# A change to a kernel

A Trainium2 kernel in raw Bass. Each change is traced through the code before it is run; then its result is given, and at the end why.

## The inputs

From the reference program:

~~~python
kernel_name = 'mk_recurrent_d1_jaxref_r8_281d79'
~~~

The reference program's inputs, by name, type and shape:

~~~text
L0_attn_x: float32 [16, 256, 128]
L0_attn_Wq: float32 [128, 128]
L0_attn_Aq: float32 [128, 8]
L0_attn_Bq: float32 [8, 128]
L0_attn_Wk: float32 [128, 128]
L0_attn_Ak: float32 [128, 8]
L0_attn_Bk: float32 [8, 128]
L0_attn_Wv: float32 [128, 128]
L0_attn_Av: float32 [128, 8]
L0_attn_Bv: float32 [8, 128]
L0_attn_Wp: float32 [128, 128]
L0_ffn_W1: float32 [8, 128, 512]
L0_ffn_b1: float32 [8, 512]
L0_ffn_W2: float32 [8, 512, 128]
L0_ffn_b2: float32 [8, 128]
L0_ffn_Wr: float32 [128, 8]
L0_ffn_br: float32 [8]
~~~

## The kernel

This version passes the check below. Parts that the changes do not touch are left out, as marked.

~~~python
from contextlib import ExitStack
import numpy as np
import concourse.bass as bass
import concourse.mybir as mybir
F32 = mybir.dt.float32
BF16 = mybir.dt.bfloat16
I32 = mybir.dt.int32
U32 = mybir.dt.uint32
ALU = mybir.AluOpType
ACT = mybir.ActivationFunctionType
AX = mybir.AxisListType
P = 128
NB, T, D = 16, 256, 128
NT = NB * T // P
H, DH = 16, 8
NP = H // 2
BLK = 64
NBLK = T // BLK
RANK = 8
LORA_SCALE = 16 / RANK
E, HID = 8, 512
NC_H = HID // P
WE = HID + NC_H * D + NC_H
WB = WE + 2 * NC_H
SLOT_TILES = (NB * T + E * (P - 1)) // P
EPS = 1e-5
LN_GROUPS = (slice(0, NT // 4), slice(NT // 4, NT))
NEG = -1e30
PLACES_Q = (slice(0, 3), slice(3, 6, 2), slice(4, 5))
PLACES_K = (slice(2, 5), slice(0, 6, 5), slice(1, 2))
TERMS = 6
CONST_ROW = 48
MAX_ROW = 54
LOADS = 4
UNITS = ([(3, (p, p + 1)) for p in range(0, NP, 2)] + [(2, (p, p + 1)) for p in range(0, NP, 2)]
         + [(1, tuple(range(p, p + 4))) for p in (0, 4)] + [(0, tuple(range(NP)))])
NU = len(UNITS)
PV_AFTER = {1: (0, 1), 3: (2, 3), 5: (4, 5), 7: (6, 7), 8: (8,), 9: (9,), 10: (10,)}
NPV = len(PV_AFTER)
XT_G = 4
XT_GROUPS = -(-SLOT_TILES // XT_G)
XS_CHUNKS = ((0, 4), (4, 16), (16, SLOT_TILES))
TURNS = SLOT_TILES // 3
EXPERTS_AFTER, GATE_STEP, GATE_TILES = 4, 5, 3
GATE_CHUNKS = {GATE_STEP + c: (GATE_TILES * c, GATE_TILES * (c + 1)) for c in range(8)} | {14: (24, 28), 15: (28, 32)}
GATE_STEPS = list(GATE_CHUNKS)
GATE_OF = {n: c for c, (n0, n1) in enumerate(GATE_CHUNKS.values()) for n in range(n0, n1)}
RESIDUAL_STEP = [max(b + 2, GATE_STEPS[GATE_OF[2 * b + 1]]) for b in range(NB)]
XS_CHUNKS = ((0, 4), (4, 16), (16, SLOT_TILES))
TURNS = SLOT_TILES // 3
EXPERTS_AFTER, GATE_STEP, CHUNKS = 4, 5, 8
RESIDUALS = {5: (0, 1), 6: (2, 3), 7: (4, 5), 8: (6,), 9: (7,), 10: (8,), 11: (9,), 12: (10,), 13: (11,), 14: (12,), 15: (13,), 16: (14, 15)}
def program(nc, x, w_dense, lora, br, w_experts, const_f32, const_bf16, q_const_rows, k_const_rows, out):
    x_tiles = x.rearrange("b (j p) d -> p (b j) d", p=P)
    out_tiles = out.rearrange("b (j p) d -> p (b j) d", p=P)
    qk_dram = nc.dram_tensor("qk_parts", [NB, 2, TERMS, P, T], BF16).ap()
    xs_dram = nc.dram_tensor("sorted_rows", [SLOT_TILES * P, D], F32).ap()
    y_dram = nc.dram_tensor("expert_rows", [SLOT_TILES * P, D], F32).ap()
    const_bf16, q_const_rows, k_const_rows = (a.bitcast(BF16) for a in (const_bf16, q_const_rows, k_const_rows))
    ctx = ExitStack()
    with ctx:
        def sb(name, shape, dt=F32):
            return ctx.enter_context(nc.sbuf_tensor(name, shape, dt))
        def sem(name):
            return ctx.enter_context(nc.semaphore(name))
        bank = [ctx.enter_context(nc.psum_tensor(f"bank{i}", [P, 512], F32)) for i in range(8)]
# ... lines 67 to 97 left out
        w_slots = sb("w_slots", [P, 3, WB])
# ... lines 99 to 101 left out
        parts = slots_flat[:, 4 * T:10 * T].bitcast(BF16).rearrange("p (r c s t) -> p r c s t", r=2, c=3, s=2)
# ... lines 103 to 110 left out
        tile_expert = sb("tile_expert", [1, SLOT_TILES], I32)
        q_plain_all, k_plain_all = sb("q_plain", [P, 2, NP, T], BF16), sb("k_plain", [P, 2, NP, T], BF16)
        q_plain, k_plain = ([a[:, r] for r in range(2)] for a in (q_plain_all, k_plain_all))
        q_diag_all, k_diag_all = sb("q_diag", [P, 2, NP, 2, T], BF16), sb("k_diag", [P, 2, NP, 2, T], BF16)
        q_diag, k_diag = ([a[:, r] for r in range(2)] for a in (q_diag_all, k_diag_all))
# ... lines 116 to 121 left out
        nmaxT = [sb(f"nmaxT{r}", [3 * NP, 2 * T], BF16) for r in range(2)]
# ... lines 123 to 126 left out
        w_all = sb("w_all", [P, E, WB])
# ... lines 128 to 130 left out
        y_slot = sb("y_slot", [P, 3, D])
# ... lines 132 to 144 left out
        S = {n: sem(n) for n in names}
        def wait(eng, name, value):
            if not isinstance(value, int) or value > 0:
                eng.wait_ge(S[name], value)
# ... lines 149 to 151 left out
        def attention_steps(body, eng, experts=None):
            body(0, 0, False)
            with eng.Fori(0, EXPERTS_AFTER // 2) as k:
                body(k * 2 + 1, 1, False)
                body(k * 2 + 2, 0, False)
            if experts:
                experts()
            with eng.Fori(EXPERTS_AFTER // 2, 6) as k:
                body(k * 2 + 1, 1, True)
                body(k * 2 + 2, 0, True)
            for i in (13, 14, 15):
                body(i, i % 2, i in GATE_CHUNKS)
        def has(i, low, high):
            return not isinstance(i, int) or low <= i <= high
        def projection_steps(turn, project, eng, between=None):
            turn(0, 0, True)
            turn(1, 1, True)
            project(0, 0, True)
            turn(2, 0, False)
            project(1, 1, True)
            if between:
                between()
            with eng.Fori(1, NB // 2 - 1) as k:
                turn(k * 2 + 1, 1, False)
                project(k * 2, 0, False)
                turn(k * 2 + 2, 0, False)
                project(k * 2 + 1, 1, False)
            turn(NB - 1, 1, False)
            project(NB - 2, 0, False)
            project(NB - 1, 1, False)
        def expert_steps(body, eng):
            for t in range(3):
                body(t, t)
            with eng.Fori(1, SLOT_TILES // 3) as k:
                for r in range(3):
                    body(k * 3 + r, r)
        block = ctx.enter_context(nc.Block())
        @block.sync
        def _(sp):
            for c in range(4):
                tiles = slice(c * NT // 4, (c + 1) * NT // 4)
                sp.dma_start(x_all[:, tiles, :], x_tiles[:, tiles, :]).then_inc(S[f"x_in{c}"], 16)
                if c == 1:
                    for dst, src in ((dense[:, :], w_dense), (lora_sb[:, :], lora), (cf[:, :], const_f32),
# ... lines 196 to 198 left out
            for a in range(2):
                rows = slice(64 * a + CONST_ROW, 64 * a + 64)
                for plain, diag, src in ((q_plain_all, q_diag_all, q_const_rows), (k_plain_all, k_diag_all, k_const_rows)):
                    both = src[a].unsqueeze(1).to_broadcast([16, 2, NP * T])
                    sp.dma_start(plain[rows].rearrange("x r p t -> x r (p t)"), both).then_inc(S["const_rows_in"], 16)
                    for r in range(2):
                        sp.dma_start(diag[rows, r, :, a], src[a].rearrange("x (p t) -> x p t", p=NP)).then_inc(S["const_rows_in"], 16)
            sp.wait_ge(S["zero_src"], 1)
            sp.dma_start(xs_dram.rearrange("(p r) d -> p r d", p=P),
                         zeros[:, :].unsqueeze(1).to_broadcast([P, SLOT_TILES, D])).then_inc(S["zeros_out"], 16)
            def store_parts(b, r):
                for part in range(3):
                    sp.wait_ge(S[f"part{part + 1}_done"], b + 1)
                    for s, places in enumerate((PLACES_Q, PLACES_K)):
                        dst = qk_dram[bass.ds(b, 1), s, places[part]].rearrange("o c p t -> p (o c) t")
                        copies = len(range(*places[part].indices(TERMS)))
                        sp.dma_start(dst, parts[:, r, part, s].unsqueeze(1).to_broadcast([P, copies, T])).then_inc(S[f"qk_out{r}"], 16)
            def load_stack(dst, diag, is_q, b, name):
                for a in range(2):
                    src = qk_dram[bass.ds(b, 1), 0 if is_q else 1, :, 64 * a:64 * a + 64].rearrange("o c x t -> (o c) x t")
                    rows = slice(64 * a, 64 * a + CONST_ROW)
                    if diag:
                        sp.dma_start(dst[rows, :, a], src).then_inc(S[name], 16)
                    else:
                        sp.dma_start(dst[rows].rearrange("r p t -> r (p t)"),
                                     src.rearrange("c (d p) t -> c d (p t)", p=NP)).then_inc(S[name], 16)
            def load_for_max(b, r):
                load_stack(q_diag[r], True, True, b, f"qd_ks_in{r}")
                load_stack(k_plain[r], False, False, b, f"qd_ks_in{r}")
            def load_for_probs(b, r):
                load_stack(q_plain[r], False, True, b, f"qs_kd_in{r}")
                load_stack(k_diag[r], True, False, b, f"qs_kd_in{r}")
            def load_max_rows(b, r):
                sp.wait_ge(S["nmaxT_done"], b + 1)
                for a in range(2):
                    rows = slice(64 * a + MAX_ROW, 64 * a + MAX_ROW + 3)
                    sp.dma_start(q_plain[r][rows], nmaxT[r][:, a * T:(a + 1) * T]).then_inc(S[f"max_in{r}"], 16)
            def load_expert(e):
                sp.dma_start(w_all[:, bass.ds(e, 1), 0:WE].rearrange("p o f -> p (o f)"),
                             w_experts[bass.ds(e, 1)].rearrange("o p f -> (o p) f")).then_inc(S["experts_in"], 16)
            def store_batches(k0, k1):
                with sp.Fori(k0, k1) as k:
                    for r in range(2):
                        store_parts(k * 2 + r, r)
                    load_expert(k)
            store_batches(0, NB // 4)
            sp.wait_ge(S["const_rows_in"], 16 * 12)
            for r in range(2):
                sp.wait_ge(S[f"qk_out{r}"], 96)
            load_for_max(0, 0)
            load_for_max(1, 1)
            load_for_probs(0, 0)
            store_batches(NB // 4, NB // 2)
            for r in range(2):
                sp.wait_ge(S[f"qk_out{r}"], 96 * NB // 2)
            load_max_rows(0, 0)
            load_for_max(2, 0)
            def store_out(b0, b1):
                sp.wait_ge(S["res_done"], b1)
                tiles = slice(2 * b0, 2 * b1)
                sp.dma_start(out_tiles[:, tiles, :], s_all[:, tiles, :]).then_inc(S["stored"], 16)
            def step(i, r, gate):
                if has(i, 0, 14):
                    wait(sp, "st_ps", i * NU)
                    load_for_probs(i + 1, 1 - r)
                if has(i, 0, 12):
                    sp.wait_ge(S["s_ps"], (i + 2) * NU)
                    load_for_max(i + 3, 1 - r)
                if has(i, 0, 14):
                    load_max_rows(i + 1, 1 - r)
                if isinstance(i, int) and i >= 13:
                    store_out(*{13: (0, 11), 14: (11, 12), 15: (12, 13)}[i])
            def experts():
                sp.wait_ge(S["scattered"], 16 * NT)
                sp.wait_ge(S["pv_ps"], (EXPERTS_AFTER + 1) * NPV)
                rows = xs_dram.rearrange("(t p) d -> p t d", p=P)
                for c, (t0, t1) in enumerate(XS_CHUNKS):
                    sp.dma_start(xs_all[:, t0:t1, :], rows[:, t0:t1, :]).then_inc(S[f"xs_in{c}"], 16)
            attention_steps(step, sp, experts)
            for b in (13, 14, 15):
                store_out(b, b + 1)
            sp.wait_ge(S["stored"], 6 * 16)
        @block.gpsimd
        def _(pool):
# ... lines 283 to 291 left out
            pool.wait_ge(S["vd_one"], 2)
            def keep(b, r, first):
                pool.wait_ge(S["xn_done"], 2 * b + 2)
                pool.wait_ge(S["vd_one"], 2)
                pool.tensor_copy(xn_all[:, bass.ds(b * 2, 2), :], xn_slot[:, r]).then_inc(S["xn_kept"], 1)
            def third_part(b, r, first):
                if not first:
                    pool.wait_ge(S[f"qk_out{r}"], (b - r) * 48)
                pool.wait_ge(S["part2_done"], b + 1)
                pool.tensor_tensor(parts[:, r, 2], rem[:, r].rearrange("p (s t) -> p s t", s=2), parts[:, r, 1], ALU.subtract).then_inc(S["part3_done"], 1)
            projection_steps(keep, third_part, pool)
            def spread_v(b, r):
# ... lines 304 to 321 left out
                                   c_bc[:, :].unsqueeze(1).to_broadcast([P, n1 - n0, D]), ALU.add).then_inc(S["fz"], 1)
            def gate_product(c):
                n0, n1 = GATE_CHUNKS[GATE_STEPS[c]]
                pool.wait_ge(S["fr"], 2 * (c + 1))
                pool.tensor_tensor(y_tok[:, n0:n1, :], y_tok[:, n0:n1, :],
                                   gate_e[GATE_STEPS[c] % 2][:, 0:(n1 - n0) * D].rearrange("p (j d) -> p j d", d=D), ALU.mult).then_inc(S["fg"], 1)
            def residual(b):
                tiles = slice(2 * b, 2 * b + 2)
                pool.wait_ge(S["s_done"], b + 1)
                pool.wait_ge(S["fg"], GATE_OF[2 * b + 1] + 1)
                pool.tensor_tensor(s_all[:, tiles, :], s_all[:, tiles, :], y_tok[:, tiles, :], ALU.mult).then_inc(S["fs"], 1)
                pool.wait_ge(S["fs"], b + 1)
                pool.tensor_tensor(s_all[:, tiles, :], s_all[:, tiles, :], x_all[:, tiles, :], ALU.add).then_inc(S["res_done"], 1)
# ... lines 335 to 363 left out
        def _(act):
# ... lines 365 to 369 left out
            def turn_x(b, r, first):
                act.wait_ge(S["xT_ps"], b + 1)
                if not first:
                    act.wait_ge(S["lg_ps"], b - 1)
                act.activation(xnT_slot[:, r, :], bank[r][:, 0:T], ACT.Copy).then_inc(S["xT_done"], 1)
            def evacuate(b, r, first):
                act.wait_ge(S["qk_ps"], b + 1)
                if not first:
                    act.wait_ge(S[f"qk_out{r}"], (b - r) * 48)
                act.activation(parts[:, r, 0], bank[2 + r][:, :].rearrange("p (s t) -> p s t", s=2), ACT.Copy).then_inc(S["part1_done"], 1)
                act.wait_ge(S["v_ps"], b + 1)
                act.activation(v_all[:, bass.ds(b, 1)].rearrange("p o n h d -> p (o n h d)"),
                               bank[4 + r][:, 0:T], ACT.Copy).then_inc(S["v_done"], 1)
                act.wait_ge(S["rem_done"], b + 1)
                act.activation(parts[:, r, 1], rem[:, r].rearrange("p (s t) -> p s t", s=2), ACT.Copy).then_inc(S["part2_done"], 1)
            projection_steps(turn_x, evacuate, act, lambda: deviation(1))
            def max_rows(b, r):
                act.wait_ge(S["mT_ps"], b + 1)
                if has(b, 2, 15):
                    act.wait_ge(S[f"max_in{r}"], (b - r) * 16)
                act.activation(nmaxT[r][:, :], bank[5][0:3 * NP, :], ACT.Copy).then_inc(S["nmaxT_done"], 1)
            def out_o2T(b):
                act.wait_ge(S["o2T_ps"], b + 1)
                act.activation(o2T[:, :], bank[7][:, 0:2 * P], ACT.Copy).then_inc(S["o2T_done"], 1)
            def out_s(b):
                act.wait_ge(S["s_out_ps"], b + 1)
                act.activation(s_all[:, bass.ds(b * 2, 2), :], bank[7][:, 2 * P:4 * P].rearrange("p (j d) -> p j d", d=D),
                               ACT.Copy).then_inc(S["s_done"], 1)
            max_rows(0, 0)
            act.wait_ge(S["experts_in"], 16 * E)
            act.activation(rb1[:, :, :], w_all[:, :, HID + NC_H * D:WE], ACT.Relu).then_inc(S["crelu"], 1)
            act.wait_ge(S["c_mm"], 1)
            act.activation(c_row[:, :], bank[4][0:1, 0:D], ACT.Copy).then_inc(S["c_row_done"], 1)
            act.wait_ge(S["c_bc_ps"], 1)
            act.activation(c_bc[:, :], bank[4][:, D:2 * D], ACT.Copy).then_inc(S["c_bc_done"], 1)
            def gate_exp(i, r):
                if isinstance(i, int):
                    (n0, n1), c = GATE_CHUNKS[i], GATE_STEPS.index(i)
                    tiles, width = slice(n0, n1), n1 - n0
                else:
                    c = i - GATE_STEP
                    tiles, width = bass.ds(c * GATE_TILES, GATE_TILES), GATE_TILES
                act.wait_ge(S["fz"], c + 1)
                act.wait_ge(S["y_done"], SLOT_TILES)
                act.activation(gate_e[r][:, 0:width * D].rearrange("p (j d) -> p j d", d=D), y_tok[:, tiles, :],
                               ACT.Exp, scale=-1.0).then_inc(S["fe"], 1)
            def step(i, r, gate):
                for u in range(NU):
                    n, pairs, ln_u = lens(u)
                    w = ln_u * len(pairs)
                    act.wait_ge(S["st_ps"], i * NU + u + 1)
                    wait(act, "pv_ps", i * NPV)
                    act.activation(probs[:, u, 0:w], bank[2 + (u + r) % 2][:, 0:w], ACT.Exp).then_inc(S["exp_done"], 1)
                    if has(i, 0, 14) and u == 4:
                        max_rows(i + 1, 1 - r)
                    if has(i, 1, 15):
                        if u == 7:
                            out_o2T(i - 1)
                        if u == 9:
                            out_s(i - 1)
                    if gate and u == 6:
                        gate_exp(i, r)
                act.wait_ge(S["pv_ps"], (i + 1) * NPV)
                wait(act, "otok_ps", i)
                act.activation(oT[:, :], bank[4][:, :], ACT.Copy).then_inc(S["oT_done"], 1)
            def experts():
                act.wait_ge(S["tile_expert_done"], 1)
                act.wait_ge(S["bias_done"], 2)
                def turn_xs(g):
                    n = min(XT_G, SLOT_TILES - g * XT_G)
                    act.wait_ge(S["xsT_ps"], g + 1)
                    act.activation(xs_all[:, g * XT_G:g * XT_G + n, :], bank[6 + g % 2][:, 0:n * P].rearrange("p (t d) -> p t d", d=D),
                                   ACT.Copy).then_inc(S["xsT_done"], 1)
                def copy_weights(t, r):
                    wait(act, "y_ps", t - 2)
                    e = act.value_load(tile_expert[0:1, bass.ds(t, 1)], min_val=0, max_val=E - 1)
                    act.activation(w_slot[r], w_all[:, bass.ds(e, 1), :].rearrange("p o f -> p (o f)"), ACT.Copy).then_inc(S["w_done"], 1)
                def keep_y(t, r, turn):
                    act.wait_ge(S["y_ps"], t + 1)
                    if not (isinstance(turn, int) and turn == 0):
                        act.wait_ge(S[f"y_out{r}"], turn * 16)
                    act.activation(y_slot[:, r, :], bank[3 + r][:, 0:D], ACT.Copy).then_inc(S["y_done"], 1)
                    act.wait_ge(S["y_done"], t + 1)
                    act.dma_start(y_dram[bass.ds(t * P, P), :], y_slot[:, r, :]).then_inc(S[f"y_out{r}"], 16)
                copy_weights(0, 0)
                turn_xs(0)
                copy_weights(1, 1)
                for g in range(1, XT_GROUPS):
                    turn_xs(g)
                for r in range(3):
                    copy_weights(r + 2, (r + 2) % 3)
                    keep_y(r, r, 0)
                with act.Fori(1, TURNS - 1) as k:
                    for r in range(3):
                        copy_weights(k * 3 + r + 2, (r + 2) % 3)
                        keep_y(k * 3 + r, r, k)
                copy_weights(SLOT_TILES - 1, 2)
                for r in range(3):
                    keep_y(SLOT_TILES - 3 + r, r, TURNS - 1)
            attention_steps(step, act, experts)
            out_o2T(NB - 1)
            out_s(NB - 1)
        @block.vector
        def _(dve):
            seq = [0]
            def then(ins):
                seq[0] += 1
                ins.then_inc(S["dve_seq"], 1)
                dve.wait_ge(S["dve_seq"], seq[0])
# ... lines 479 to 539 left out
            def choose():
                iota3 = iota8.unsqueeze(1).to_broadcast(shape)
                then(dve.tensor_reduce(r32[:, 0, :], lg, AX.X, ALU.max))
                then(dve.tensor_tensor(m3[0], lg, r32[:, 0, :].unsqueeze(2).to_broadcast(shape), ALU.is_equal))
                then(dve.scalar_tensor_tensor(m3[1], m3[0], -float(E), iota3, ALU.mult, ALU.add))
                then(dve.tensor_reduce(r32[:, 1, :], m3[1], AX.X, ALU.min))
                then(dve.tensor_scalar(r32[:, 1, :], r32[:, 1, :], float(E), None, ALU.add))
                then(dve.tensor_tensor(m3[0], iota3, r32[:, 1, :].unsqueeze(2).to_broadcast(shape), ALU.is_equal))
                dve.tensor_copy(onehot_b[:, :, :], m3[0]).then_inc(S["onehot_done"], 1)
            def place():
                dve.wait_ge(S["rank_ps"], 2)
                dve.memset(r32[:, 2, :], 0.0)
                then(dve.tensor_copy(m3[1], bank[7][:, NT * E:2 * NT * E].rearrange("p (n e) -> p n e", e=E)))
                for e in range(E):
                    last = dve.tensor_tensor_scan(m3[2][:, :, e], m3[1][:, :, e], r32[:, 2, :], 0.0, ALU.add, ALU.add)
                then(last)
                then(dve.tensor_scalar(r8[:, 0, :], m3[2][:, NT - 1, :], float(P - 1), None, ALU.add))
                then(dve.tensor_copy(r8i[:, 0, :], r8[:, 0, :]))
                then(dve.tensor_scalar(r8i[:, 1, :], r8i[:, 0, :], P.bit_length() - 1, None, ALU.arith_shift_right))
                then(dve.tensor_copy(r8[:, 1, :], r8i[:, 1, :]))
                then(dve.tensor_tensor_scan(r8[:, 2, :], r8[:, 1, :], r32[:, 2, 0:E], 0.0, ALU.add, ALU.add))
                then(dve.tensor_tensor(r8[:, 3, :], r8[:, 2, :], r8[:, 1, :], ALU.subtract))
                then(dve.tensor_scalar(r8[:, 4, :], r8[:, 3, :], float(P), None, ALU.mult))
                then(dve.tensor_tensor(m3[3], m3[2], m3[1], ALU.subtract))
                then(dve.tensor_tensor(m3[4], bank[7][:, 0:NT * E].rearrange("p (n e) -> p n e", e=E), m3[3], ALU.add))
                then(dve.tensor_tensor(m3[5], m3[4], r8[:, 4, :].unsqueeze(1).to_broadcast(shape), ALU.add))
                then(dve.tensor_tensor(m3[4], m3[5], m3[0], ALU.mult))
                then(dve.tensor_reduce(r32[:, 3, :], m3[4], AX.X, ALU.add))
                dve.tensor_copy(slot_of[:, :], r32[:, 3, :]).then_inc(S["slots_done"], 1)
                te_shape = [1, SLOT_TILES, E]
                then(dve.tensor_tensor(te_cmp[:, :, :], iota_tile.unsqueeze(2).to_broadcast(te_shape),
                                       r8[0:1, 2, :].unsqueeze(1).to_broadcast(te_shape), ALU.is_ge))
                then(dve.tensor_reduce(te_f[:, 0, :], te_cmp[:, :, :], AX.X, ALU.add))
                then(dve.tensor_scalar(te_f[:, 1, :], te_f[:, 0, :], float(E - 1), None, ALU.min))
                dve.tensor_copy(tile_expert[:, :], te_f[:, 1, :]).then_inc(S["tile_expert_done"], 1)
            def unit_max(b, r, u):
                n, pairs, ln_u = lens(u)
                dve.wait_ge(S["s_ps"], b * NU + u + 1)
                dve.tensor_reduce(row_max[r][:, n, pairs[0]:pairs[-1] + 1],
                                  bank[(u + r) % 2][:, 0:ln_u * len(pairs)].rearrange("p (c k) -> p c k", k=ln_u),
                                  AX.X, ALU.max).then_inc(S["max_done"], 1)
            def max_parts(b, r):
                dve.wait_ge(S["max_done"], (b + 1) * NU)
                if has(b, 2, 15):
                    dve.wait_ge(S["mT_ps"], b - 1)
                dve.tensor_scalar(nmax[r][:, :, 0, :], row_max[r][:, :, :], -1.0, None, ALU.mult).then_inc(S["nmax1"], 1)
                dve.wait_ge(S["nmax1"], b + 1)
                dve.scalar_tensor_tensor(nmax_rem[:, :, :], row_max[r][:, :, :], -1.0, nmax[r][:, :, 0, :],
                                         ALU.mult, ALU.subtract).then_inc(S["nmax_r"], 1)
                dve.wait_ge(S["nmax_r"], b + 1)
                dve.tensor_copy(nmax[r][:, :, 1, :], nmax_rem[:, :, :]).then_inc(S["nmax2"], 1)
                dve.wait_ge(S["nmax2"], b + 1)
                dve.tensor_tensor(nmax[r][:, :, 2, :], nmax_rem[:, :, :], nmax[r][:, :, 1, :], ALU.subtract).then_inc(S["nmax3"], 1)
            def divide(b):
                dve.wait_ge(S["otok_ps"], b + 1)
                ov = bank[6][:, :].rearrange("p (c k) -> p c k", k=16)
                wait(dve, "o2T_ps", b)
                dve.reciprocal(rz[:, :], ov[:, :, DH]).then_inc(S["rz_done"], 1)
                dve.wait_ge(S["rz_done"], b + 1)
                dve.tensor_tensor(o_tok[:, :, :].rearrange("p j (c d) -> p (j c) d", d=DH), ov[:, :, 0:DH],
                                  rz[:, :].unsqueeze(2).to_broadcast([P, 2 * H, DH]), ALU.mult).then_inc(S["otok_done"], 1)
            for b in range(2):
                for u in range(NU):
                    unit_max(b, b, u)
                max_parts(b, b)
            choose()
            dve.wait_ge(S["experts_in"], 16 * E)
            b1 = w_all[:, :, HID + NC_H * D:WE]
            dve.tensor_scalar(w_all[:, :, WE:WE + NC_H], b1, -1.0, None, ALU.mult).then_inc(S["bias_done"], 1)
            dve.tensor_scalar(w_all[:, :, WE + NC_H:WB], b1, 0.0, None, ALU.min).then_inc(S["bias_done"], 1)
            def gate_recip(i, r, u):
                c, n = (GATE_STEPS.index(i), GATE_CHUNKS[i][1] - GATE_CHUNKS[i][0]) if isinstance(i, int) else (i - GATE_STEP, GATE_TILES)
                e = gate_e[r][:, 0:n * D]
                if u == 7:
                    dve.wait_ge(S["fe"], c + 1)
                    dve.tensor_scalar(e, e, 1.0, None, ALU.add).then_inc(S["fd"], 1)
                    dve.wait_ge(S["fd"], c + 1)
                if u in (8, 10):
                    half = e[:, 0:n * D // 2] if u == 8 else e[:, n * D // 2:]
                    dve.reciprocal(half, half).then_inc(S["fr"], 1)
            def step(i, r, gate):
                for u in range(NU):
                    if has(i, 0, 13):
                        unit_max(i + 2, r, u)
                    if u == 3 and has(i, 1, 15):
                        divide(i - 1)
                    if gate:
                        gate_recip(i, r, u)
                if has(i, 0, 13):
                    max_parts(i + 2, r)
                if isinstance(i, int) and i == 0:
                    place()
            def relu(t, r):
                dve.wait_ge(S["h_ps"], t + 1)
                wait(dve, "y_ps", t - 2)
                for c in range(NC_H):
                    last = dve.tensor_scalar(hT[:, r, c, :], bank[r][:, c * P:(c + 1) * P], w_slot[r][:, WE + c:WE + c + 1],
                                             w_slot[r][:, WE + NC_H + c:WE + NC_H + c + 1], ALU.max, ALU.add)
                last.then_inc(S["h_done"], 1)
            attention_steps(step, dve, lambda: expert_steps(relu, dve))
            divide(NB - 1)
        @block.tensor
        def _(pe):
# ... lines 643 to 648 left out
            def turn(b, r, first):
                pe.wait_ge(S["xn_done"], 2 * b + 2)
                if not first:
                    pe.wait_ge(S["xT_done"], b - 1)
                for j in range(2):
                    last = pe.transpose(bank[r][:, j * P:(j + 1) * P], xn_slot[:, r, j, :], ident_f)
                last.then_inc(S["xT_ps"], 1)
            def project(b, r, first):
                pe.wait_ge(S["xT_done"], b + 1)
                if not first:
                    pe.wait_ge(S["rem_done"], b - 1)
                by_block = xnT_slot[:, r, :].rearrange("p (k i) -> p i k", k=NBLK)
                for n in range(2):
                    last = pe.matmul(bank[2 + r][:, n * T:(n + 1) * T], w_eff[:, n, :], by_block, start=(n == 0),
                                     stop=True, skip_group_check=True)
                last.then_inc(S["qk_ps"], 1)
                if not first:
                    pe.wait_ge(S["v_done"], b - 1)
                for n in range(NBLK):
                    for a in range(2):
                        last = pe.matmul(bank[4 + r][64 * a:64 * a + 64, n * BLK:(n + 1) * BLK], xnT_slot[:, r, n * BLK:(n + 1) * BLK],
                                         w_eff[:, 2, 64 * a:64 * a + 64], start=(n == 0), stop=True, skip_group_check=True)
                last.then_inc(S["v_ps"], 1)
                if not first:
                    pe.wait_ge(S["lg_done"], b - 1)
                for j in range(2):
                    last = pe.matmul(bank[6 + r][:, j * E:(j + 1) * E], xnT_slot[:, r, j * P:(j + 1) * P], wr_sb[:, :],
                                     start=(j == 0), stop=True, skip_group_check=True)
                last.then_inc(S["lg_ps"], 1)
# ... lines 678 to 690 left out
            def count():
                pe.wait_ge(S["onehot_done"], 1)
                oh = onehot_b[:, :, :].rearrange("p n e -> p (n e)")
                pe.matmul(bank[7][:, 0:NT * E], before_b, oh, start=True, stop=True, skip_group_check=True).then_inc(S["rank_ps"], 1)
                pe.matmul(bank[7][:, NT * E:2 * NT * E], ones_b, oh, start=True, stop=True, skip_group_check=True).then_inc(S["rank_ps"], 1)
            def blocks(columns, low, high):
                return columns.rearrange("p (i k) -> p i k", k=NBLK)[:, :, low:high]
            def max_scores(b, r, u):
                n, pairs, ln_u = lens(u)
                if u == 0:
                    pe.wait_ge(S[f"qd_ks_in{r}"], (b - r) * (LOADS * 8) + LOADS * 16)
                wait(pe, "max_done", b * NU + u - 1)
                ps = bank[(u + r) % 2]
                for c, p in enumerate(pairs):
                    pe.matmul(ps[:, c * ln_u:(c + 1) * ln_u], q_diag[r][:, p].rearrange("x h t -> x (h t)")[:, n::NBLK], blocks(k_plain[r][:, p, :], 0, n + 1),
                              start=(c == 0), stop=False, skip_group_check=True)
                pe.matmul(ps[:, 0:ln_u * len(pairs)].rearrange("p (c k) -> p c k", k=ln_u)[:, :, n::n + 1], ident_b,
                          mask_qk.unsqueeze(1).to_broadcast([P, len(pairs), BLK]), start=False, stop=True,
                          skip_group_check=True).then_inc(S["s_ps"], 1)
# ... lines 710 to 723 left out
            def values(b, r, u):
                if u == 1:
                    pe.wait_ge(S["vdiag_done"], b + 1)
                    wait(pe, "oT_done", b)
                pe.wait_ge(S["exp_done"], b * NU + u + 1)
                for w in PV_AFTER[u]:
                    n, pairs, ln_u = lens(w)
                    kb = NBLK - 1 - n
                    for c, p in enumerate(pairs):
                        j, g = p % 4, p // 4
                        by_block = bank[4][32 * j:32 * j + 32, g * T:(g + 1) * T].rearrange("p (k i) -> p i k", k=NBLK)
                        last = pe.matmul(by_block[:, :, kb:NBLK], v_diag[r][:, kb, p, :],
                                         probs[:, w, c * ln_u:(c + 1) * ln_u], start=(kb == 0 and g == 0), stop=(kb == NBLK - 1),
                                         skip_group_check=True)
                last.then_inc(S["pv_ps"], 1)
            def turn_max(b, r):
                pe.wait_ge(S["nmax3"], b + 1)
                wait(pe, "nmaxT_done", b)
                for n in range(NBLK):
                    last = pe.matmul(bank[5][0:3 * NP, n::NBLK], nmax[r][:, n].rearrange("p c h -> p (c h)"), ident_b, start=(n == 0),
                                     stop=True, skip_group_check=True)
                last.then_inc(S["mT_ps"], 1)
# ... lines 746 to 758 left out
            def out_project(b):
                pe.wait_ge(S["o2T_done"], b + 1)
                for j in range(2):
                    last = pe.matmul(bank[7][:, (2 + j) * P:(3 + j) * P], o2T[:, j * P:(j + 1) * P], wp_sb[:, :],
                                     start=True, stop=True, skip_group_check=True)
                last.then_inc(S["s_out_ps"], 1)
            pe.wait_ge(S["rem_done"], NB)
            pe.wait_ge(S["v_done"], NB)
            pe.wait_ge(S["lg_done"], NB)
            for u in range(NU):
                max_scores(0, 0, u)
            turn_max(0, 0)
            for u in range(NU):
# ... lines 772 to 774 left out
            def step(i, r, gate):
                for u in range(NU):
                    scores(i, r, u)
                    if has(i, 0, 13):
                        max_scores(i + 2, r, u)
                    if u - 1 in PV_AFTER:
                        values(i, r, u - 1)
                    if has(i, 0, 14) and u == 3:
                        turn_max(i + 1, 1 - r)
                    if has(i, 1, 15):
                        if u == 1:
                            turn_o(i - 1)
                        if u == 6:
                            turn_o_back(i - 1)
                        if u == 8:
                            out_project(i - 1)
                values(i, r, NU - 1)
                if isinstance(i, int) and i == 0:
                    count()
            def experts():
                b = EXPERTS_AFTER
                pe.wait_ge(S["max_done"], (b + 3) * NU)
                pe.wait_ge(S["exp_done"], (b + 1) * NU)
                pe.wait_ge(S["oT_done"], b + 1)
                pe.wait_ge(S["nmaxT_done"], b + 2)
                pe.wait_ge(S["s_done"], b)
                def turn_xs(g):
                    tiles = range(g * XT_G, min((g + 1) * XT_G, SLOT_TILES))
                    for c, (t0, t1) in enumerate(XS_CHUNKS):
                        if t0 <= tiles[0] < t1:
                            pe.wait_ge(S[f"xs_in{c}"], 16)
                    wait(pe, "xsT_done", g - 1)
                    for c, t in enumerate(tiles):
                        last = pe.transpose(bank[6 + g % 2][:, c * P:(c + 1) * P], xs_all[:, t, :], ident_f)
                    last.then_inc(S["xsT_ps"], 1)
                def hidden(t, r):
                    pe.wait_ge(S["xsT_done"], XT_GROUPS if not isinstance(t, int) else t // XT_G + 1)
                    pe.wait_ge(S["w_done"], t + 1)
                    wait(pe, "h_done", t - 2)
                    for c in range(NC_H):
                        last = pe.matmul(bank[r][:, c * P:(c + 1) * P], w_slot[r][:, c * P:(c + 1) * P],
                                         xs_all[:, bass.ds(t, 1), :].rearrange("p o d -> p (o d)"), start=(c == 0),
                                         stop=True, skip_group_check=True)
                    last.then_inc(S["h_ps"], 1)
                def output(t, r):
                    pe.wait_ge(S["h_done"], t + 1)
                    wait(pe, "y_done", t - 2)
                    for c in range(NC_H):
                        last = pe.matmul(bank[3 + r][:, 0:D], hT[:, r, c, :], w_slot[r][:, HID + c * D:HID + (c + 1) * D],
                                         start=(c == 0), stop=(c == NC_H - 1))
                    last.then_inc(S["y_ps"], 1)
                for g in range(XT_GROUPS):
                    turn_xs(g)
                    if g == 1:
                        hidden(0, 0)
                hidden(1, 1)
                output(0, 0)
                hidden(2, 2)
                output(1, 1)
                with pe.Fori(1, TURNS) as k:
                    for r in range(3):
                        hidden(k * 3 + r, r)
                        output(k * 3 + r - 1, (r + 2) % 3)
                output(SLOT_TILES - 1, 2)
                pe.wait_ge(S["y_done"], SLOT_TILES)
# ... lines 840 to 844 left out
    def bf16_bits(a):
        u = np.asarray(a, np.float32).view(np.uint32)
        return ((u + 0x7fff + ((u >> 16) & 1)) >> 16).astype(np.uint16)
    def value(bits):
        return (bits.astype(np.uint32) << 16).view(np.float32)
# ... lines 850 to 873 left out
def kernel(L0_attn_x, L0_attn_Wq, L0_attn_Aq, L0_attn_Bq, L0_attn_Wk, L0_attn_Ak, L0_attn_Bk, L0_attn_Wv, L0_attn_Av,
# ... lines 875 to 877 left out
    def pair_order(w):
        w = np.asarray(w)
        return w.reshape(w.shape[0], NP, 2, DH).transpose(0, 2, 3, 1).reshape(w.shape[0], H * DH)
# ... lines 881 to 884 left out
    w_experts = np.concatenate([w1, w2.reshape(E, NC_H, P, D).transpose(0, 2, 1, 3).reshape(E, P, NC_H * D),
                                b1.reshape(E, NC_H, P).transpose(0, 2, 1)], axis=2)
# ... lines 887 to 898 left out
    args = [nc.dram_tensor(n, a.shape, mybir.dt.from_np(a.dtype), kind="ExternalInput").ap() for n, a in arrays.items()]
    out = nc.dram_tensor("out", (NB, T, D), F32, kind="ExternalOutput").ap()
# ... lines 901 to 904 left out
~~~

## The check

Each version is built for the chip and then run in the instruction-level simulator with its race detector on. The run must end, and the outputs must be finite and agree with the reference within bounds. A version can fail by a data race, a semaphore race, a deadlock, NaN or inf, wrong values, a read of memory that it has not written, or a refusal by the build. The simulator fills memory that was never written with NaN and refuses most reads of bytes that still belong to an earlier tile.

## Change 1, to the kernel above

~~~diff
--- before.py
+++ after.py
@@ -179,12 +179,6 @@
             turn(NB - 1, 1, False)
             project(NB - 2, 0, False)
             project(NB - 1, 1, False)
-        def expert_steps(body, eng):
-            for t in range(3):
-                body(t, t)
-            with eng.Fori(1, SLOT_TILES // 3) as k:
-                for r in range(3):
-                    body(k * 3 + r, r)
         block = ctx.enter_context(nc.Block())
         @block.sync
         def _(sp):
@@ -207,12 +201,16 @@
             sp.dma_start(xs_dram.rearrange("(p r) d -> p r d", p=P),
                          zeros[:, :].unsqueeze(1).to_broadcast([P, SLOT_TILES, D])).then_inc(S["zeros_out"], 16)
             def store_parts(b, r):
-                for part in range(3):
+                for part in range(2):
                     sp.wait_ge(S[f"part{part + 1}_done"], b + 1)
                     for s, places in enumerate((PLACES_Q, PLACES_K)):
                         dst = qk_dram[bass.ds(b, 1), s, places[part]].rearrange("o c p t -> p (o c) t")
                         copies = len(range(*places[part].indices(TERMS)))
                         sp.dma_start(dst, parts[:, r, part, s].unsqueeze(1).to_broadcast([P, copies, T])).then_inc(S[f"qk_out{r}"], 16)
+                sp.wait_ge(S["part3_done"], b + 1)
+                both = qk_dram[bass.ds(b, 1)].rearrange("o s c p t -> p (o s c) t")
+                first, second = PLACES_Q[2].start, TERMS + PLACES_K[2].start
+                sp.dma_start(both[:, first:second + 1:second - first], parts[:, r, 2]).then_inc(S[f"qk_out{r}"], 16)
             def load_stack(dst, diag, is_q, b, name):
                 for a in range(2):
                     src = qk_dram[bass.ds(b, 1), 0 if is_q else 1, :, 64 * a:64 * a + 64].rearrange("o c x t -> (o c) x t")
@@ -222,6 +220,17 @@
                     else:
                         sp.dma_start(dst[rows].rearrange("r p t -> r (p t)"),
                                      src.rearrange("c (d p) t -> c d (p t)", p=NP)).then_inc(S[name], 16)
+            def load_for_max(b, r):
+                load_stack(q_diag[r], True, True, b, f"qd_ks_in{r}")
+                load_stack(k_plain[r], False, False, b, f"qd_ks_in{r}")
+            def load_for_probs(b, r):
+                load_stack(q_plain[r], False, True, b, f"qs_kd_in{r}")
+                load_stack(k_diag[r], True, False, b, f"qs_kd_in{r}")
+            def load_max_rows(b, r):
+                sp.wait_ge(S["nmaxT_done"], b + 1)
+                for a in range(2):
+                    rows = slice(64 * a + MAX_ROW, 64 * a + MAX_ROW + 3)
+                    sp.dma_start(q_plain[r][rows], nmaxT[r][:, a * T:(a + 1) * T]).then_inc(S[f"max_in{r}"], 16)
             def load_for_max(b, r):
                 load_stack(q_diag[r], True, True, b, f"qd_ks_in{r}")
                 load_stack(k_plain[r], False, False, b, f"qd_ks_in{r}")
@@ -244,13 +253,28 @@
             store_batches(0, NB // 4)
             sp.wait_ge(S["const_rows_in"], 16 * 12)
             for r in range(2):
-                sp.wait_ge(S[f"qk_out{r}"], 96)
+                sp.wait_ge(S[f"qk_out{r}"], 80)
+            def store_batches(k0, k1):
+                with sp.Fori(k0, k1) as k:
+                    for r in range(2):
+                        store_parts(k * 2 + r, r)
+            def load_experts(e0, e1):
+                sp.dma_start(w_all[:, e0:e1, 0:WE], w_experts.rearrange("e p f -> p e f")[:, e0:e1, :]).then_inc(S["experts_in"], 16)
+            store_batches(0, 3)
+            sp.wait_ge(S["const_rows_in"], 16 * 12)
+            for r in range(2):
+                sp.wait_ge(S[f"qk_out{r}"], 80)
             load_for_max(0, 0)
+            load_experts(0, E // 2)
+            store_batches(3, 5)
             load_for_max(1, 1)
+            load_experts(E // 2, E)
+            store_batches(5, 7)
             load_for_probs(0, 0)
-            store_batches(NB // 4, NB // 2)
             for r in range(2):
-                sp.wait_ge(S[f"qk_out{r}"], 96 * NB // 2)
+                store_parts(NB - 2 + r, r)
+            for r in range(2):
+                sp.wait_ge(S[f"qk_out{r}"], 80 * NB // 2)
             load_max_rows(0, 0)
             load_for_max(2, 0)
             def store_out(b0, b1):
@@ -274,6 +298,12 @@
                 rows = xs_dram.rearrange("(t p) d -> p t d", p=P)
                 for c, (t0, t1) in enumerate(XS_CHUNKS):
                     sp.dma_start(xs_all[:, t0:t1, :], rows[:, t0:t1, :]).then_inc(S[f"xs_in{c}"], 16)
+                def store_y(t, r):
+                    sp.wait_ge(S["y_done"], t + 1)
+                    sp.dma_start(y_dram[bass.ds(t * P, P), :], y_slot[:, r, :]).then_inc(S[f"y_out{r}"], 16)
+                with sp.Fori(0, TURNS) as k:
+                    for r in range(3):
+                        store_y(k * 3 + r, r)
             attention_steps(step, sp, experts)
             for b in (13, 14, 15):
                 store_out(b, b + 1)
@@ -296,7 +326,7 @@
                 pool.tensor_copy(xn_all[:, bass.ds(b * 2, 2), :], xn_slot[:, r]).then_inc(S["xn_kept"], 1)
             def third_part(b, r, first):
                 if not first:
-                    pool.wait_ge(S[f"qk_out{r}"], (b - r) * 48)
+                    pool.wait_ge(S[f"qk_out{r}"], (b - r) * 40)
                 pool.wait_ge(S["part2_done"], b + 1)
                 pool.tensor_tensor(parts[:, r, 2], rem[:, r].rearrange("p (s t) -> p s t", s=2), parts[:, r, 1], ALU.subtract).then_inc(S["part3_done"], 1)
             projection_steps(keep, third_part, pool)
@@ -322,7 +352,7 @@
                                    c_bc[:, :].unsqueeze(1).to_broadcast([P, n1 - n0, D]), ALU.add).then_inc(S["fz"], 1)
             def gate_product(c):
                 n0, n1 = GATE_CHUNKS[GATE_STEPS[c]]
-                pool.wait_ge(S["fr"], 2 * (c + 1))
+                pool.wait_ge(S["fr"], (NU - 3) * (c + 1))
                 pool.tensor_tensor(y_tok[:, n0:n1, :], y_tok[:, n0:n1, :],
                                    gate_e[GATE_STEPS[c] % 2][:, 0:(n1 - n0) * D].rearrange("p (j d) -> p j d", d=D), ALU.mult).then_inc(S["fg"], 1)
             def residual(b):
@@ -375,7 +405,7 @@
             def evacuate(b, r, first):
                 act.wait_ge(S["qk_ps"], b + 1)
                 if not first:
-                    act.wait_ge(S[f"qk_out{r}"], (b - r) * 48)
+                    act.wait_ge(S[f"qk_out{r}"], (b - r) * 40)
                 act.activation(parts[:, r, 0], bank[2 + r][:, :].rearrange("p (s t) -> p s t", s=2), ACT.Copy).then_inc(S["part1_done"], 1)
                 act.wait_ge(S["v_ps"], b + 1)
                 act.activation(v_all[:, bass.ds(b, 1)].rearrange("p o n h d -> p (o n h d)"),
@@ -396,7 +426,7 @@
                 act.activation(s_all[:, bass.ds(b * 2, 2), :], bank[7][:, 2 * P:4 * P].rearrange("p (j d) -> p j d", d=D),
                                ACT.Copy).then_inc(S["s_done"], 1)
             max_rows(0, 0)
-            act.wait_ge(S["experts_in"], 16 * E)
+            act.wait_ge(S["experts_in"], 32)
             act.activation(rb1[:, :, :], w_all[:, :, HID + NC_H * D:WE], ACT.Relu).then_inc(S["crelu"], 1)
             act.wait_ge(S["c_mm"], 1)
             act.activation(c_row[:, :], bank[4][0:1, 0:D], ACT.Copy).then_inc(S["c_row_done"], 1)
@@ -427,7 +457,7 @@
                             out_o2T(i - 1)
                         if u == 9:
                             out_s(i - 1)
-                    if gate and u == 6:
+                    if gate and u == 1:
                         gate_exp(i, r)
                 act.wait_ge(S["pv_ps"], (i + 1) * NPV)
                 wait(act, "otok_ps", i)
@@ -441,31 +471,18 @@
                     act.activation(xs_all[:, g * XT_G:g * XT_G + n, :], bank[6 + g % 2][:, 0:n * P].rearrange("p (t d) -> p t d", d=D),
                                    ACT.Copy).then_inc(S["xsT_done"], 1)
                 def copy_weights(t, r):
+                    e = act.value_load(tile_expert[0:1, bass.ds(t, 1)], min_val=0, max_val=E - 1)
                     wait(act, "y_ps", t - 2)
-                    e = act.value_load(tile_expert[0:1, bass.ds(t, 1)], min_val=0, max_val=E - 1)
                     act.activation(w_slot[r], w_all[:, bass.ds(e, 1), :].rearrange("p o f -> p (o f)"), ACT.Copy).then_inc(S["w_done"], 1)
-                def keep_y(t, r, turn):
-                    act.wait_ge(S["y_ps"], t + 1)
-                    if not (isinstance(turn, int) and turn == 0):
-                        act.wait_ge(S[f"y_out{r}"], turn * 16)
-                    act.activation(y_slot[:, r, :], bank[3 + r][:, 0:D], ACT.Copy).then_inc(S["y_done"], 1)
-                    act.wait_ge(S["y_done"], t + 1)
-                    act.dma_start(y_dram[bass.ds(t * P, P), :], y_slot[:, r, :]).then_inc(S[f"y_out{r}"], 16)
                 copy_weights(0, 0)
                 turn_xs(0)
                 copy_weights(1, 1)
                 for g in range(1, XT_GROUPS):
                     turn_xs(g)
-                for r in range(3):
-                    copy_weights(r + 2, (r + 2) % 3)
-                    keep_y(r, r, 0)
-                with act.Fori(1, TURNS - 1) as k:
+                copy_weights(2, 2)
+                with act.Fori(1, TURNS) as k:
                     for r in range(3):
-                        copy_weights(k * 3 + r + 2, (r + 2) % 3)
-                        keep_y(k * 3 + r, r, k)
-                copy_weights(SLOT_TILES - 1, 2)
-                for r in range(3):
-                    keep_y(SLOT_TILES - 3 + r, r, TURNS - 1)
+                        copy_weights(k * 3 + r, r)
             attention_steps(step, act, experts)
             out_o2T(NB - 1)
             out_s(NB - 1)
@@ -546,13 +563,14 @@
                 then(dve.tensor_scalar(r32[:, 1, :], r32[:, 1, :], float(E), None, ALU.add))
                 then(dve.tensor_tensor(m3[0], iota3, r32[:, 1, :].unsqueeze(2).to_broadcast(shape), ALU.is_equal))
                 dve.tensor_copy(onehot_b[:, :, :], m3[0]).then_inc(S["onehot_done"], 1)
-            def place():
+            def running_counts():
                 dve.wait_ge(S["rank_ps"], 2)
                 dve.memset(r32[:, 2, :], 0.0)
                 then(dve.tensor_copy(m3[1], bank[7][:, NT * E:2 * NT * E].rearrange("p (n e) -> p n e", e=E)))
                 for e in range(E):
                     last = dve.tensor_tensor_scan(m3[2][:, :, e], m3[1][:, :, e], r32[:, 2, :], 0.0, ALU.add, ALU.add)
                 then(last)
+            def segments():
                 then(dve.tensor_scalar(r8[:, 0, :], m3[2][:, NT - 1, :], float(P - 1), None, ALU.add))
                 then(dve.tensor_copy(r8i[:, 0, :], r8[:, 0, :]))
                 then(dve.tensor_scalar(r8i[:, 1, :], r8i[:, 0, :], P.bit_length() - 1, None, ALU.arith_shift_right))
@@ -560,12 +578,14 @@
                 then(dve.tensor_tensor_scan(r8[:, 2, :], r8[:, 1, :], r32[:, 2, 0:E], 0.0, ALU.add, ALU.add))
                 then(dve.tensor_tensor(r8[:, 3, :], r8[:, 2, :], r8[:, 1, :], ALU.subtract))
                 then(dve.tensor_scalar(r8[:, 4, :], r8[:, 3, :], float(P), None, ALU.mult))
+            def token_slots():
                 then(dve.tensor_tensor(m3[3], m3[2], m3[1], ALU.subtract))
                 then(dve.tensor_tensor(m3[4], bank[7][:, 0:NT * E].rearrange("p (n e) -> p n e", e=E), m3[3], ALU.add))
                 then(dve.tensor_tensor(m3[5], m3[4], r8[:, 4, :].unsqueeze(1).to_broadcast(shape), ALU.add))
                 then(dve.tensor_tensor(m3[4], m3[5], m3[0], ALU.mult))
                 then(dve.tensor_reduce(r32[:, 3, :], m3[4], AX.X, ALU.add))
                 dve.tensor_copy(slot_of[:, :], r32[:, 3, :]).then_inc(S["slots_done"], 1)
+            def tile_experts():
                 te_shape = [1, SLOT_TILES, E]
                 then(dve.tensor_tensor(te_cmp[:, :, :], iota_tile.unsqueeze(2).to_broadcast(te_shape),
                                        r8[0:1, 2, :].unsqueeze(1).to_broadcast(te_shape), ALU.is_ge))
@@ -598,25 +618,27 @@
                 dve.wait_ge(S["rz_done"], b + 1)
                 dve.tensor_tensor(o_tok[:, :, :].rearrange("p j (c d) -> p (j c) d", d=DH), ov[:, :, 0:DH],
                                   rz[:, :].unsqueeze(2).to_broadcast([P, 2 * H, DH]), ALU.mult).then_inc(S["otok_done"], 1)
+            choose()
             for b in range(2):
                 for u in range(NU):
                     unit_max(b, b, u)
                 max_parts(b, b)
-            choose()
-            dve.wait_ge(S["experts_in"], 16 * E)
+            dve.wait_ge(S["experts_in"], 32)
             b1 = w_all[:, :, HID + NC_H * D:WE]
             dve.tensor_scalar(w_all[:, :, WE:WE + NC_H], b1, -1.0, None, ALU.mult).then_inc(S["bias_done"], 1)
             dve.tensor_scalar(w_all[:, :, WE + NC_H:WB], b1, 0.0, None, ALU.min).then_inc(S["bias_done"], 1)
             def gate_recip(i, r, u):
                 c, n = (GATE_STEPS.index(i), GATE_CHUNKS[i][1] - GATE_CHUNKS[i][0]) if isinstance(i, int) else (i - GATE_STEP, GATE_TILES)
                 e = gate_e[r][:, 0:n * D]
-                if u == 7:
+                if u == 2:
                     dve.wait_ge(S["fe"], c + 1)
                     dve.tensor_scalar(e, e, 1.0, None, ALU.add).then_inc(S["fd"], 1)
                     dve.wait_ge(S["fd"], c + 1)
-                if u in (8, 10):
-                    half = e[:, 0:n * D // 2] if u == 8 else e[:, n * D // 2:]
-                    dve.reciprocal(half, half).then_inc(S["fr"], 1)
+                if u > 2:
+                    w = n * D // (NU - 3)
+                    piece = e[:, (u - 3) * w:(u - 2) * w]
+                    dve.reciprocal(piece, piece).then_inc(S["fr"], 1)
+            ROUTING = {1: running_counts, 4: segments, 7: token_slots, 10: tile_experts}
             def step(i, r, gate):
                 for u in range(NU):
                     if has(i, 0, 13):
@@ -625,10 +647,10 @@
                         divide(i - 1)
                     if gate:
                         gate_recip(i, r, u)
+                    if isinstance(i, int) and i == 0 and u in ROUTING:
+                        ROUTING[u]()
                 if has(i, 0, 13):
                     max_parts(i + 2, r)
-                if isinstance(i, int) and i == 0:
-                    place()
             def relu(t, r):
                 dve.wait_ge(S["h_ps"], t + 1)
                 wait(dve, "y_ps", t - 2)
@@ -636,7 +658,29 @@
                     last = dve.tensor_scalar(hT[:, r, c, :], bank[r][:, c * P:(c + 1) * P], w_slot[r][:, WE + c:WE + c + 1],
                                              w_slot[r][:, WE + NC_H + c:WE + NC_H + c + 1], ALU.max, ALU.add)
                 last.then_inc(S["h_done"], 1)
-            attention_steps(step, dve, lambda: expert_steps(relu, dve))
+            def keep_y(t, r, turn):
+                dve.wait_ge(S["y_ps"], t + 1)
+                if turn is not None:
+                    dve.wait_ge(S[f"y_out{r}"], turn * 16)
+                dve.tensor_copy(y_slot[:, r, :], bank[3 + r][:, 0:D]).then_inc(S["y_done"], 1)
+            def experts():
+                relu(0, 0)
+                for t in (1, 2):
+                    relu(t, t)
+                    keep_y(t - 1, t - 1, None)
+                relu(3, 0)
+                keep_y(2, 2, None)
+                for t in (4, 5):
+                    relu(t, t - 3)
+                    keep_y(t - 1, t - 4, 1)
+                with dve.Fori(2, TURNS) as k:
+                    relu(k * 3, 0)
+                    keep_y(k * 3 - 1, 2, k - 1)
+                    for r in (1, 2):
+                        relu(k * 3 + r, r)
+                        keep_y(k * 3 + r - 1, r - 1, k)
+                keep_y(SLOT_TILES - 1, 2, TURNS - 1)
+            attention_steps(step, dve, experts)
             divide(NB - 1)
         @block.tensor
         def _(pe):
@@ -765,6 +809,7 @@
             pe.wait_ge(S["rem_done"], NB)
             pe.wait_ge(S["v_done"], NB)
             pe.wait_ge(S["lg_done"], NB)
+            count()
             for u in range(NU):
                 max_scores(0, 0, u)
             turn_max(0, 0)
@@ -789,8 +834,6 @@
                         if u == 8:
                             out_project(i - 1)
                 values(i, r, NU - 1)
-                if isinstance(i, int) and i == 0:
-                    count()
             def experts():
                 b = EXPERTS_AFTER
                 pe.wait_ge(S["max_done"], (b + 3) * NU)
~~~

### Trace

1. Hunks in order.
 - `expert_steps` removed.
 - `store_parts`: part 3 becomes one strided DMA, so 5 DMAs per batch instead of 6 on `qk_out{r}`.
 - `load_for_max`, `load_for_probs`, `load_max_rows` are defined a second time.
 - SP prologue: waits 96 become 80, and a second `store_batches` and `load_experts` are added, with calls (0,3), (3,5), (5,7) and a final pair; `experts_in` is involved.
 - SP `experts`: `store_y` loop on `y_slot`, `y_out{r}`.
 - GpSimd: `qk_out` 48 to 40; `fr` 2 to `NU - 3`.
 - ScalarE: 48 to 40; `experts_in` wait 32; `gate_exp` at u==1; `keep_y` removed; `copy_weights` loop.
 - VectorE: `place` split in four; `choose` earlier; `experts_in` 32; eight reciprocal pieces; `keep_y` added.
 - TensorE: `count()` moved before the scores (bank 7).

2. Strided store. `first` = 4 and `second` = 6 + 1 = 7, so `both[:, 4:8:3]` picks places 4 and 7 of 12: q place 4 and k place 1, which match `PLACES_Q[2]` and `PLACES_K[2]`. `parts[:, r, 2]` is [P, 2, T]. Shapes agree. Per batch: 2 + 2 + 1 DMAs, 80 counts. `(b - r) * 40` gives 80 at b = 2, 320 at b = 8. The arithmetic closes for one store per batch.

3. Repeated definitions of the load helpers have identical bodies, so they only rebind names. Nothing changes there.

4. SP prologue: is the old prologue still executed? The lines `store_batches(0, NB // 4)` and `sp.wait_ge(S["const_rows_in"], 16 * 12)` stand in the hunk as unchanged context, and no minus line removes the old `def store_batches`, whose body ends in `load_expert(k)`. Hence the order is: old `store_batches(0, 4)`, wait 80, new definition, `store_batches(0, 3)`, wait 80, and so on.
 - Old call: k = 0..3 stores batches 0..7 and loads experts 0..3, four increments of 16 on `experts_in`.
 - New call: k = 0..2 stores batches 0..5 again.
 - Then (3,5) stores 6..9, (5,7) stores 10..13, and the last pair 14 and 15. Batches 6 and 7 are therefore also stored twice.

5. What does the second store of batch 0 read? Its waits are `part1_done`, `part2_done`, `part3_done` >= 1, all long met. `parts[:, r, ...]` has two slots, r = 0 and r = 1. The old call ended with `part3_done` >= 8, so slot 0 then holds batch 6 or something later. The store to `qk_dram[0]` writes another batch's terms over the right ones, so q and k of batches 0 to 5 become wrong.

6. Is that read ordered with the next writer of slot 0? ScalarE `evacuate(8, 0, False)` waits `qk_out0` >= (8 - 0) * 40 = 320. Old-call stores of batches 0, 2, 4, 6 give 4 * 80 = 320. That wait is therefore met with no help from the repeated store. `parts[:, 0, 0]` is then written by `act.activation(parts[:, r, 0], ...)` while SP's repeated DMA of batch 0 may read it. SP's waits ask only for `part1_done` >= 1, and ScalarE's ask nothing of the repeated DMA. The wait `qk_out{r}` >= 80 before the call concerns only the first batch. Nothing orders the pair: a data race on SBUF. The same holds for r = 1 with b = 9, and for GpSimd's write of `parts[:, r, 2]`.

7. The count is damaged too. The repeated DMAs add to `qk_out0` while batch 6's may still be in flight, because SP waits for 80 and not 320. The Trainium skill's DMA page says that completion is not FIFO per issuing engine and that two DMAs in flight on one semaphore can let a wait pass early. So 320 can be reached with part of batch 6's store outstanding: a semaphore race in the same place.
 Later, `sp.wait_ge(S[f"qk_out{r}"], 80 * NB // 2)` wants 640, while 12 batches per slot are issued (4 + 3 + 2 + 2 + 1), 960 in all, so it passes before the real last stores.

8. `experts_in`: ScalarE and VectorE wait for 32. The intended sources are two half loads, 16 each. The surviving old call gives four more increments, so two of the single-expert loads already make 32. VectorE then reads `b1 = w_all[:, :, HID + NC_H * D:WE]` over all eight experts. Experts 4 to 7 arrive only through `load_experts(E // 2, E)`, after `store_batches(3, 5)` and `load_for_max(1, 1)`. VectorE runs `max_parts(1, 1)` first, which needs `load_for_max(1, 1)`, yet the half load is issued after that and no wait covers it. That is a second race and possibly an unwritten read, later in time than step 6. `load_experts(0, E // 2)` also rewrites experts 0 to 3.

9. Could SP hang in the prologue? Every repeated wait has a lower target than one already passed, and extra increments only raise the counts. No cycle appears here.

10. Expert pipeline. SLOT_TILES = (4096 + 1016) // 128 = 39, TURNS = 13. VectorE runs relu 0, then relu 1 and keep 0, relu 2 and keep 1, relu 3 and keep 2, relu 4 and keep 3 with `y_out0` >= 16, relu 5 and keep 4; from k = 2, relu 6 and keep 5 with `y_out2` >= 16; at the end keep 38 with `y_out2` >= 192. SP stores tile t after `y_done` >= t + 1, so SBUF slot reuse is closed. Weights: `copy_weights(3, 0)` waits `y_ps` >= 1, which means output(0) is complete after relu(0), so the slot is free.

11. Gate pieces: NU = 11, eight pieces at u = 3..10; n = 3 gives 48 columns each, n = 4 gives 64. `fr` rises by 8 per chunk, and GpSimd waits `8 * (c + 1)`. That closes.

12. Moved routing: `choose()` now precedes `unit_max`, and `count()` runs before step 0 behind `onehot_done`. VectorE finishes reading bank 7 in step 0, before `divide(0)`; `out_s` and `out_project` come in step 1. `turn_o`, `turn_o_back` and `scores` are left out, so their bank waits cannot be settled, but this does not bear on the finding.

13. Weighing. The repeated store of steps 4 to 6 happens in the projection phase, before the expert pipeline. Its unordered read of `parts` against the ScalarE write of batch 8 stands on every schedule. The shared count of step 7 is a rival name for the same fault, and wrong values would follow if no detector intervened. The `experts_in` race is met later. The forecast is a data race on `parts` first, with a semaphore race as the nearest alternative.

Verdict before the run: it fails with a data race (chance of passing: 3 in 100).

### Result

The version failed with a data race.

~~~text
RaceCondition: Single-core race (core 0)
READ(w_slots) without proper synchronization with prior op WRITE(w_slots) which is Activation instruction #37, but this READ is only synchronized with Activation instructions through #35. The current op is SDMA packets on HWDGE queue of SP (qSPDynamicHW) engines 0,1,2,3,4,5,6,7,8,9,10,11,12,13,14,15 (#66 on engine 0).
Prior Instruction I-1201 : ACT Activation wait:S[qk_out0]>=R[Activation_tmp_1198] out=[dt.bfloat16@w_slots_set+2048:[[6216, 128], [1, 512]]] in=[dt.float32@bank2_set:[[512, 128], [1, 512]], 0, 1, 0] func=ActivationFunctionType.Copy  update:S[part1_done]++1
Current Instruction I-173 :  SP DMACopy out=[dt.bfloat16@qk_parts_set:R[SP_tmp_171][[256, 128], [32768, 3], [1, 256]], R64[SP_bcreg1_lo:SP_bcreg1_hi]] in=[dt.bfloat16@w_slots_set+2048:[[6216, 128], [0, 3], [1, 256]], R64[SP_bcreg1_lo:SP_bcreg1_hi]] queue=qSPDynamicHW mode=Copy oob_is_err=True cce_op=AluOpType.bypass single_packet=False ant_dge_precooked=True  update:S[qk_out0]+=16
~~~

## Trying a fix

Step 6 found it: the race is on `parts` slot 0, offset 2048 in `w_slots`. I-1201, ACT #37, is `evacuate` behind `qk_out0`; I-173 is SP's three-copy part-1 store, synchronized only through #35. Steps 4, 7 and 8 name the surviving old calls that the patch removes.

~~~diff
--- before.py
+++ after.py
@@ -246,13 +246,4 @@
                 sp.dma_start(w_all[:, bass.ds(e, 1), 0:WE].rearrange("p o f -> p (o f)"),
                              w_experts[bass.ds(e, 1)].rearrange("o p f -> (o p) f")).then_inc(S["experts_in"], 16)
-            def store_batches(k0, k1):
-                with sp.Fori(k0, k1) as k:
-                    for r in range(2):
-                        store_parts(k * 2 + r, r)
-                    load_expert(k)
-            store_batches(0, NB // 4)
-            sp.wait_ge(S["const_rows_in"], 16 * 12)
-            for r in range(2):
-                sp.wait_ge(S[f"qk_out{r}"], 80)
             def store_batches(k0, k1):
                 with sp.Fori(k0, k1) as k:
~~~

Each batch is now stored once: 3 + 2 + 2 + 1 stores per slot, 8 * 80 = 640 counts, so the `(b - r) * 40` waits cover every earlier store. `experts_in` receives exactly two increments of 16, matching the waits for 32. The main remaining risk is that the first race hid a fault in the earlier routing, the `y_slot` handover or the earlier gate exponential, whose GpSimd ordering rests on left-out lines. Chance of passing: 85 in 100.

The patched version passed the check.

The pass confirms that storing each batch once closes the race; the patched version was not run on a chip. It cures the fault and adds no order. The removed lines were the old definition of `store_batches`, its one remaining call and the waits after that call, which the new prologue repeats, so nothing of the new schedule is given up. An unused `load_expert` and the second, identical load helpers remain, harmless. The GpSimd ordering that the try names rests on left-out lines and stays unread.

## Why change 1 failed

The deciding rule is reuse by count: `evacuate` may overwrite a slot once `qk_out{r}` has reached the total of all stores that read it. That total holds only if each batch is stored once.

Before the change it did: two calls of `store_batches` that together cover NB // 2 turns once, 96 counts a batch against `(b - r) * 48`.

On a chip the fault does harm: even without an overlap, the slot holds batch 6 or later when its bytes go to `qk_dram[0]` (not run).

The trace in hindsight. The trace's forecast was right, and steps 4 and 6 decided it.

Step 9 is false in "Every repeated wait has a lower target than one already passed": the repeated `const_rows_in` wait has the same target, 16 * 12 = 192, and the repeated `qk_out{r}` wait the same 80. Its finding of no hang stands.

The second fault, step 8, is absent from the patched version: with `load_expert` no longer called, 32 on `experts_in` needs both half loads. Step 7's surplus is gone too. Step 12 left bank waits open on left-out lines; the failing result does not reach them, and the pass raised no objection.

To carry over. When a change adds a new definition and call of a loop helper, check whether calls of the old definition still run, and recount each shared semaphore over all calls that remain against the waits that guard slot reuse.
